# A change to a kernel

A Trainium2 kernel in raw Bass. Each change is traced through the code before it is run; then its result is given, and at the end why.

## The inputs

From the reference program:

~~~python
kernel_name = 'mk_seq_postln_d1_jaxref_r4_8657d5'
~~~

The reference program's inputs, by name, type and shape:

~~~text
L0_attn_x: float32 [1, 4096, 512]
L0_attn_w_qkv: float32 [512, 1536]
L0_attn_w_out: float32 [512, 512]
L0_attn_decay_param: float32 [16]
L0_ffn_gate_w: float32 [64, 512]
L0_ffn_gate_up_proj: float32 [64, 512, 384]
L0_ffn_down_proj: float32 [64, 192, 512]
L0_ffn_shared_gate_w: float32 [384, 512]
L0_ffn_shared_up_w: float32 [384, 512]
L0_ffn_shared_down_w: float32 [512, 384]
~~~

## The kernel

This version passes the check below. Parts that the changes do not touch are left out, as marked.

~~~python
from contextlib import ExitStack
import numpy as np
import concourse.bass as bass
from concourse import mybir
F32 = mybir.dt.float32
F32R = mybir.dt.float32r
BF16 = mybir.dt.bfloat16
U32 = mybir.dt.uint32
ALU = mybir.AluOpType
ACT = mybir.ActivationFunctionType
AX = mybir.AxisListType
P = 128
HEADS = 16
TOP_K = 6
CAP = 128
HALF = 32
BIG = 1 << 19
LOWEST, HIGHEST = -3.0e38, 3.0e38
EPS_NORM = 1e-5
EPS_DEN = 1e-6
class Map:
    def __init__(self, nc, start, end):
        self.nc, self.at, self.end = nc, start, end
    def place(self, name, shape, dt=F32):
        size = int(np.prod(shape[1:])) * (2 if dt == BF16 else 4)
        offset = self.at
        self.at += (size + 31) // 32 * 32
        assert self.at <= self.end, (name, self.at, self.end)
        return self.nc.alloc_sbuf_tensor_at(name, shape, dt, offset=offset)
def three(a_hi, a_lo, b_hi, b_lo):
    return [(a_hi, b_hi), (a_hi, b_lo), (a_lo, b_hi)]
def build(nc, x, x_t, w_qkv, w_out, decay_param, gate_t, w_gu, w_down, sg_t, su_t, sd_t, out):
    T, D = x.shape
    E, _, _, GU = w_gu.shape
    I = GU // 2
    SI = sg_t.shape[1]
    BT = 512
    NB = T // BT
    NJ = BT // P
# ... lines 40 to 55 stand in the diff
    table_dram = nc.dram_tensor("slot_table", (SLOTS, 1), U32, kind="Internal").ap()
    table_v = table_dram.rearrange("(s e) w -> s (e w)", e=E)
    wq_v = w_qkv.rearrange("(k p) n -> p k n", p=P)
    start, end = (nc.sbuf_base + 31) // 32 * 32, nc.sbuf_usable_end
    both = Map(nc, start, end)
    ident = both.place("ident", [P, P])
    minus_half = both.place("minus_half", [P, 1])
    table_sb = both.place("table_sb", [P, E], U32)
    stats = both.place("stats", [P, 6])
    mv = [both.place(f"mv{i}", [P, 2]) for i in range(4)]
    rstd = [both.place(f"rstd{i}", [P, 1]) for i in range(4)]
    shift = [both.place(f"shift{i}", [P, 1]) for i in range(4)]
    FRING = 8
    fin_sum, fin_mean, fin_square, fin_rstd, fin_shift = [both.place(f"fin_{s}", [P, FRING])
# ... lines 70 to 76 stand in the diff
    x_stage = [att.place(f"x_stage{i}", [P, BT]) for i in range(2)]
    x_hi = [att.place(f"x_hi{i}", [P, KC, BT], F32R) for i in range(2)]
    x_lo = [att.place(f"x_lo{i}", [P, KC, BT], F32R) for i in range(2)]
    projected_end = att.at
    e_sb = [att.place(f"e{i}", [P, BT]) for i in range(2)]
    relu_sb = att.place("relu", [P, BT])
    phi_k = att.place("phi_k", [P, BT])
    kv = att.place("kv", [P, BT])
    run_k = att.place("run_k", [P, BT])
    run_kv = att.place("run_kv", [P, BT])
    phi_q = att.place("phi_q", [P, BT])
    qk = [att.place(f"qk{i}", [P, BT]) for i in range(KC + 1)]
    wout_hi = att.place("wout_hi", [P, KC, D], F32R)
    wout_lo = att.place("wout_lo", [P, KC, D], F32R)
    gate_sb = att.place("gate_sb", [P, KC, E])
    before = att.place("before", [P, P], BF16)
    not_before = att.place("not_before", [P, P], BF16)
    ones = att.place("ones", [P, P], BF16)
    head_cols = att.place("head_cols", [P, KC, 2, HEADS])
    head_send = att.place("head_send", [P, KC, P], F32R)
    expert_no = att.place("expert_no", [P, E], BF16)
    decay = att.place("decay", [P, KC])
    xres = [att.place(f"xres{i}", [P, D]) for i in range(2)]
    state = att.place("state", [P, KC, 2])
    num_at = att.at
    num = [att.place(f"num{i}", [P, BT]) for i in range(KC + 2)]
    att_hi = att.place("att_hi", [P, KC, BT], F32R)
    att_lo = att.place("att_lo", [P, KC, BT], F32R)
    den = att.place("den", [P, P])
    rden = att.place("rden", [P, P])
# ... lines 107 to 131 left out
    slot_no = att.place("slot_no", [P, P])
    left_here = att.place("left_here", [P, 1])
    position = att.place("position", [P, TOP_K])
    table_f = att.place("table_f", [P, E])
    table_hot = att.place("table_hot", [P, E])
    over_num = Map(nc, num_at + 2 * 4 * BT, num_at + 4 * 4 * BT)
    expert_is = over_num.place("expert_is", [P, TOP_K, E], BF16)
    left_low = [over_num.place(f"left_low{i}", [P, TOP_K, E], BF16) for i in range(2)]
    left_high = [over_num.place(f"left_high{i}", [P, TOP_K, E], BF16) for i in range(2)]
    col_head = qk[KC][:, :]
    lane_head, lane_low, lane_junk = [num[KC + 1][:, i * P:(i + 1) * P] for i in range(3)]
    chunk = 3 * KC * P * 4
    half = KC * BT * 4
    hi_at, lo_at = both.at, both.at + KC * chunk
    xs_at = lo_at + KC * chunk
    x_at = xs_at + 2 * BT * 4
    over_lo = Map(nc, lo_at, xs_at)
    su_hi = over_lo.place("su_hi", [P, KC, SI], F32R)
    su_lo = over_lo.place("su_lo", [P, KC, SI], F32R)
    sg_lo = over_lo.place("sg_lo", [P, KC, SI], F32R)
    hid_lo = over_lo.place("hid_lo", [P, SC, BT], F32R)
    over_hi = Map(nc, hi_at, lo_at)
    x1t_lo = over_hi.place("x1t_lo", [P, KC, BT], F32R)
    sg_hi = over_hi.place("sg_hi", [P, KC, SI], F32R)
    hid_hi = over_hi.place("hid_hi", [P, SC, BT], F32R)
    silu_s = over_hi.place("silu_s", [P, BT])
    hid_s = over_hi.place("hid_s", [P, BT])
    tanh_s = Map(nc, xs_at, x_at).place("tanh_s", [P, BT])
    x1t_stage = Map(nc, x_at, x_at + half).place("x1t_stage", [P, KC, BT])
# ... lines 161 to 167 stand in the diff
    late = Map(nc, projected_end, kept_from)
# ... lines 169 to 175 stand in the diff
    xg = [late.place(f"xg{i}", [P, D + E]) for i in range(NXG - 2)]
    xgt_hi = [late.place(f"xgt_hi{i}", [P, KC, P], F32R) for i in range(2)]
    xgt_lo = [late.place(f"xgt_lo{i}", [P, KC, P], F32R) for i in range(2)]
    eo = [Map(nc, x_at + 2 * half - 4 * D, x_at + 2 * half).place("eo0", [P, D]),
          Map(nc, xs_at + 4 * BT, xs_at + 8 * BT).place("eo1", [P, D]),
          Map(nc, x_at + 4 * half - 4 * D, x_at + 4 * half).place("eo2", [P, D])]
# ... lines 182 to 195 stand in the diff
    fin_sb += [fin_map.place(f"fin{i}", [P, NJ, D]) for i in range(4, NFA)]
    odd_sb = [fin_map.place(f"odd{i}", [P, NJ, D]) for i in range(NFB)]
    squares = [Map(nc, x_at + 2 * half - 4 * D, x_at + 2 * half).place("squares0", [P, D]),
               Map(nc, x_at + 4 * half - 4 * D, x_at + 4 * half).place("squares1", [P, D])]
    NE, NEO = E, len(eo)
    PARTS = (1, 2, 0)
    stage_items = [("qkv", 0, 0), ("x", 2, 0), ("x", 3, 0)]
    stage_items += [("qkv", c, n) for c in range(KC) for n in range(3) if c + n]
    stage_items += [("out", k, 0) for k in range(KC)]
    NSTAGE = len(stage_items)
    qkv_staged = {(c, n): m + 1 for m, (kind, c, n) in enumerate(stage_items) if kind == "qkv"}
    x_staged = {c: m + 1 for m, (kind, c, n) in enumerate(stage_items) if kind == "x"}
    FIRST_SPLITS = 5
    STAGED_FROM = {}
    at_item = FIRST_SPLITS
    for c in range(KC):
        for n in range(3):
            many = 1 if c + 1 < KC or n < 2 else 2
            STAGED_FROM[c, n] = range(at_item, min(at_item + many, NSTAGE))
            at_item += many
    OUT = {(2, 2): 0, (3, 0): 1, (3, 1): 2, (3, 2): 3}
    DIVIDE = {(1, 0): 0, (1, 1): 1, (1, 2): 2, (2, 0): 3}
    def x_load_no(b, k):
        return k if b == 0 else 2 + (b - 1) * KC + k
    def tile_of(it, c):
        i = it * KC + c - 2 * KC + 1
        return i if 0 <= i < NT else None
    def divide_at(it, c, at):
        return DIVIDE[c, at] if (c, at) in DIVIDE and 0 <= it - 1 < NB else None
    def out_at(it, c, at):
        return (it - 1, OUT[c, at]) if (c, at) in OUT and 0 <= it - 1 < NB else None
    def sums_at(it, c, at):
        return c == 0 and at == 0 and 0 <= it - 1 < NB
    WARM = 26
    LAST = NT - NJ
    HOT = LAST - 1
    AMONG_LAST = 8
    done = AMONG_LAST
    BEFORE_EXPERTS = (1, 3, 1)
    HEAD = 2
    done += sum(BEFORE_EXPERTS)
    fills_of = []
    first_units, total = done, EARLY * UNITS + HEAD
    for e in range(NE):
        n = 0
        while done < total and (done - first_units) * NE < (e + 1) * (total - first_units):
            done += 1
            n += 1
        fills_of.append(n)
# ... lines 245 to 251 stand in the diff
        if i % UNITS >= 2 * SC:
            pair = i % UNITS - 2 * SC
            fin_order += [(EARLY + i // UNITS, j) for j in (2 * pair, 2 * pair + 1)]
        fin_order += [early.pop(0) for _ in range(EARLY_AFTER.get(i, 0))]
    fin_no = {tile: n for n, tile in enumerate(fin_order)}
    NFIN = len(fin_order)
    block_order = sorted(range(NB), key=lambda b: fin_no[b, 0])
    fin_place = {b: m for m, b in enumerate(block_order)}
    stores = [n for n in range(NFIN) if fin_order[n][1] % 2]
    def last_fin(m):
        return fin_no[block_order[m], NJ - 1]
    def odd_loads_ahead(n):
        return [m for m in range(NFB, NB) if n == min(k for k in stores if k >= last_fin(m - NFB) - 2)]
    def fin_loads_behind(n):
        return [m for m in range(NFA, NB) if n == min(k for k in stores if k >= last_fin(m - NFA) + 2)]
    eo_slot = [e % NEO for e in range(NE)]
    rows_take = {}
    with ExitStack() as ctx:
        def sem(name):
# ... lines 271 to 280 stand in the diff
        stage_in, x_in, xres_in = sems("stage_in", NJ), sems("x_in", 2), sems("xres_in", 2)
        x1_out, acc_out, x1t_out, score_out = sems("x1_out", NJ), sems("acc_out", NJ), sems("x1t_out", 2), sems("score_out", 2)
        scattered = sem("scattered")
        position_done, expert_is_done, hot_built, hot_mm, table_done = (
            sem("position_done"), sem("expert_is_done"), sem("hot_built"), sem("hot_mm"), sem("table_done"))
        SCALED, ROUNDED = 1, 2
        TABLE_READ, TABLE_TURNED, TABLE_JOINED = 1, 2, 3
        gu_in, dn_in, xg_in, rows_added = sems("gu_in", NG), sems("dn_in", ND), sems("xg_in", NXG), sems("rows_added", 2)
        zeroed, shared_out, x1t_in = sem("zeroed"), sems("shared_out", SET), sem("x1t_in")
        fin_in, odd_in, fin_out = sems("fin_in", NFA), sems("odd_in", NFB), sems("fin_out", NFA)
        consts = sem("consts")
        norm_done = sem("norm_done")
        EPS_ADDED, ROOTED, SHIFTED = 1, 2, 3
        fin_mean_done, fin_var_done, fin_rstd_done, fin_shift_done = (
            sem("fin_mean_done"), sem("fin_var_done"), sem("fin_rstd_done"), sem("fin_shift_done"))
        stage_hi, x_hi_done, exp_decay, phi_parts = sem("stage_hi"), sem("x_hi_done"), sem("exp_decay"), sem("phi_parts")
        state_done, rden_hi_done, att_hi_done, applied = sem("state_done"), sem("rden_hi_done"), sem("att_hi_done"), sem("applied")
        x1t_done, e_route_done, score_done = sem("x1t_done"), sem("e_route_done"), sem("score_done")
        logits_done, neg_max_done = sem("logits_done"), sem("neg_max_done")
        shared_hi_done, x1t_hi_done, tanh_done, hid_hi_done, rows_copied = (
            sem("shared_hi_done"), sem("x1t_hi_done"), sem("tanh_done"), sem("hid_hi_done"), sem("rows_copied"))
        fin_squared, fin_applied = sem("fin_squared"), sem("fin_applied")
        xgt_hi_done, wgu_hi_done, tanh_e_done, hid_et_done, eo_done = (
            sem("xgt_hi_done"), sem("wgu_hi_done"), sem("tanh_e_done"), sem("hid_et_done"), sem("eo_done"))
        stage_lo, x_lo_first, decay_done = sem("stage_lo"), sem("x_lo_first"), sem("decay_done")
        x_lo_done, num_done = sem("x_lo_done"), sem("num_done")
        phi_k_done, run_k_done, kv_done, run_kv_done = sem("phi_k_done"), sem("run_k_done"), sem("kv_done"), sem("run_kv_done")
        phi_q_done, qk_done, den_clipped, rden_done, rden_part_done, rden_lo_done = (
            sem("phi_q_done"), sem("qk_done"), sem("den_clipped"), sem("rden_done"), sem("rden_part_done"), sem("rden_lo_done"))
        low_mask_done, head_no_done, head_send_done = sem("low_mask_done"), sem("head_no_done"), sem("head_send_done")
# ... lines 311 to 318 left out
        xgt_lo_done, wgu_lo_done, silu_e_done, hid_e_done = sem("xgt_lo_done"), sem("wgu_lo_done"), sem("silu_e_done"), sem("hid_e_done")
# ... lines 320 to 324 left out
        xgt_mm, gu_mm, ht_mm, eo_mm = sem("xgt_mm"), sem("gu_mm"), sem("ht_mm"), sem("eo_mm")
# ... lines 326 to 329 left out
        for b in range(NB):
            for c in range(SC):
                freed += [(silu_done, SC * b + c + 1), (hid_s_done, SC * b + c + 1)]
# ... lines 333 to 335 left out
        def unit_take(b):
            return 3 * STEPS + b * (2 * SC + NJ)
        def x1_slot(i):
            return (NSTAGE + i) % NJ
        block = ctx.enter_context(nc.Block())
        @block.sync
        def _(sp):
# ... lines 343 to 346 left out
                    sp.wait_ge(stage_lo, m - NJ + 1)
                if kind == "qkv":
                    src = wq_v[:, :, PARTS[n] * D + c * P:PARTS[n] * D + (c + 1) * P]
                    sp.dma_start(buf[:, :].rearrange("p (k n) -> p k n", k=KC), src).then_inc(stage_in[m % NJ], 16)
                elif kind == "x":
                    sp.dma_start(buf[:, :], x_t[c * P:(c + 1) * P, 0:BT]).then_inc(stage_in[m % NJ], 16)
                else:
                    sp.dma_start(buf[:, :], w_out[c * P:(c + 1) * P, :]).then_inc(stage_in[m % NJ], 16)
            def stage_more(splits):
                for m in splits:
                    if m + NJ < NSTAGE:
                        stage_load(m + NJ)
            def load_x(b, k):
                n = x_load_no(b, k)
                if n in (2, 3):
                    sp.wait_ge(x_lo_first, n - 1)
                elif n > 3:
                    sp.wait_ge(x_lo_done, n - 3)
                src = x_t[k * P:(k + 1) * P, b * BT:(b + 1) * BT]
                sp.dma_start(x_stage[n % 2][:, :], src).then_inc(x_in[n % 2], 16)
            def load_xres(b, j):
                i = b * NJ + j
                if i >= 2:
                    sp.wait_ge(x1_added, i - 1)
                sp.dma_start(xres[i % 2][:, :], x[i * P:(i + 1) * P, :]).then_inc(xres_in[i % 2], 16)
            def load_gate_up(e):
                if e >= NG:
                    sp.wait_ge(gu_mm, e - NG + 1)
                sp.dma_start(wgu_buf[e % NG][:, :, :], w_gu[e]).then_inc(gu_in[e % NG], 16)
# ... lines 376 to 382 stand in the diff
            def set_sums(b):
                sp.wait_ge(rows_copied, NJ * (b + 1))
                dst = acc_dram[1][b * BT:(b + 1) * BT, :].rearrange("(j p) d -> p j d", p=P)
                sp.dma_start(dst, shared_rows[b][:, :, :]).then_inc(shared_out[b], 16)
            def store_turned(i):
                sp.wait_ge(x1t_done, i + 1)
                sp.dma_start(x1t_dram[i // NJ, :, :, i % NJ * P:(i % NJ + 1) * P], x1t_sb[i % 2][:, :, :]).then_inc(x1t_out[i % 2], 16)
            def store_x1(i):
                sp.wait_ge(applied, i + 1)
                sp.dma_start(x1_dram[i * P:(i + 1) * P, 0:D], x1_sb[x1_slot(i)][:, :]).then_inc(x1_out[x1_slot(i)], 16)
                sp.dma_start(acc_dram[0][i * P:(i + 1) * P, :], x1_sb[x1_slot(i)][:, :]).then_inc(acc_out[x1_slot(i)], 16)
            def store_score(i):
                sp.wait_ge(score_done, i + 1)
                sp.dma_start(x1_dram[i * P:(i + 1) * P, D:D + E], score[i % 2][:, :]).then_inc(score_out[i % 2], 16)
            def mix(it, c, at):
                tile = out_at(it, c, at)
                if tile and tile[1] + 2 < NJ:
                    load_xres(tile[0], tile[1] + 2)
            def step(it, c):
                tile, before_tile = tile_of(it, c), tile_of(it, c - 1)
                ahead = (it + 1) * KC + c + 2
                if (it, c) == (0, 0):
                    stage_more(STAGED_FROM[c, 0])
                if ahead < NB * KC:
                    load_x(ahead // KC, ahead % KC)
                if it == 0 and c:
                    stage_more(STAGED_FROM[c, 0])
                mix(it, c, 0)
                if it == 0:
# ... lines 412 to 462 left out
            for e in range(2, ND):
# ... lines 464 to 479 left out
            sp.wait_ge(shared_split, 2 + SC)
# ... lines 481 to 495 left out
            for e in range(NE):
                if e + NG < NE:
                    load_gate_up(e + NG)
                if e and e - 1 + ND < NE:
                    load_down(e - 1 + ND)
            def load_first(m):
                b = block_order[m]
                if m >= NFA:
                    sp.wait_ge(fin_out[m % NFA], 16 * NJ // 2 * (m // NFA))
                src = acc_dram[0][b * BT:(b + 1) * BT, :].rearrange("(j p) d -> p j d", p=P)
                sp.dma_start(fin_sb[m % NFA][:, :, :], src).then_inc(fin_in[m % NFA], 16)
            def load_odd(m):
                b = block_order[m]
                if m >= NFB:
                    sp.wait_ge(fin_added, last_fin(m - NFB) + 1)
                src = acc_dram[1][b * BT:(b + 1) * BT, :].rearrange("(j p) d -> p j d", p=P)
                sp.dma_start(odd_sb[m % NFB][:, :, :], src).then_inc(odd_in[m % NFB], 16)
            sp.wait_ge(eo_done, NE)
            sp.wait_ge(rows_added[0], 16 * NE // 2)
            sp.wait_ge(rows_added[1], 16 * NE // 2)
            for m in range(NFA):
                load_first(m)
                if m < NFB:
                    load_odd(m)
            for n in stores[:-1]:
# ... lines 521 to 525 left out
                sp.dma_start(dst, fin_sb[fin_place[b] % NFA][:, j - 1:j + 1, :]).then_inc(fin_out[fin_place[b] % NFA], 16)
                for m in fin_loads_behind(n):
                    load_first(m)
            b, slot = block_order[-1], (NB - 1) % NFA
# ... lines 530 to 532 left out
            for slot in range(NFA):
                halves = NJ // 2 * len(range(slot, NB, NFA)) + (1 if slot == (NB - 1) % NFA else 0)
                sp.wait_ge(fin_out[slot], 16 * halves)
        @block.scalar
        def _(act):
            def stage_split(m):
                kind, c, n = stage_items[m]
                act.wait_ge(stage_in[m % NJ], 16 * (m // NJ + 1))
                if kind == "qkv":
                    act.copy(wqkv_hi[:, 3 * c + n, :, :], x1_sb[m % NJ][:, :].rearrange("p (k n) -> p k n", k=KC)).then_inc(stage_hi, 1)
                elif kind == "x":
                    act.copy(x_hi[0][:, c, :], x1_sb[m % NJ][:, :]).then_inc(stage_hi, 1)
                else:
                    act.copy(wout_hi[:, c, :], x1_sb[m % NJ][:, :]).then_inc(stage_hi, 1)
            def split_x(b, k):
# ... lines 548 to 551 left out
                act.copy(x_hi[b % 2][:, k, :], x_stage[n % 2][:, :]).then_inc(x_hi_done, 1)
# ... lines 553 to 564 left out
            def split_att():
                while att_at[0] < divided[0]:
# ... lines 567 to 571 left out
                    act.copy(att_hi[:, n % KC, :], num[n % len(num)][:, :]).then_inc(att_hi_done, 1)
            def apply(n, buf):
                act.wait_ge(norm_done, 3 * n + SHIFTED)
                i = n % len(mv)
                act.activation(buf, buf, ACT.Identity, bias=shift[i][:, 0:1], scale=rstd[i][:, 0:1]).then_inc(applied, 1)
# ... lines 577 to 582 left out
            def scale_score(i):
# ... lines 584 to 587 left out
                act.activation(score[i % 2][:, :], e_route[:, :], ACT.Copy, scale=r_sum[:, 0:1]).then_inc(score_done, 1)
            def apply_x1(i):
                apply(i, x1_sb[x1_slot(i)][:, :])
            def copy_turned(i):
# ... lines 592 to 595 left out
                act.copy(x1t_sb[i % 2][:, :, :], turn_ps[:, :].rearrange("p (k t) -> p k t", k=KC)).then_inc(x1t_done, 1)
            def rden_high(b):
# ... lines 598 to 600 left out
                act.copy(rden_hi[:, :], rden[:, :]).then_inc(rden_hi_done, 1)
            def copy_logits(i):
# ... lines 603 to 606 left out
                act.copy(logits[:, 0:E], small_ps[:, 0:E]).then_inc(logits_done, 1)
                act.wait_ge(top_done, i + 1)
                act.activation(neg_max[:, :], top_v[:, 0:1], ACT.Copy, scale=-1.0).then_inc(neg_max_done, 1)
# ... lines 610 to 615 left out
            def split_shared(n, name, hi, view):
                act.wait_ge(shared_in, 16 * 3)
                act.wait_ge(q_mm, KC * (NB - 1) + n + 2)
                act.copy(hi[:, :, :], view[:, :, :]).then_inc(shared_hi_done, 1)
            def split_x1t(b):
                act.wait_ge(x1t_in, 16 * (b + 1))
                act.wait_ge(q_mm, KC * (NB - 1))
                if b:
                    act.wait_ge(u_mm, SC * b)
                for k in range(KC):
                    act.copy(x1t_hi[:, k, :], x1t_stage[:, k, :]).then_inc(x1t_hi_done, 1)
# ... lines 627 to 633 left out
            def unit():
                b, part = divmod(unit_at[0], UNITS)
                unit_at[0] += 1
                if part < 2 * SC:
                    c = part // 2
                    n = SC * b + c
                    if part % 2 == 0:
# ... lines 641 to 644 left out
                        act.activation(tanh_s[:, :], ps[:, :], ACT.Tanh, scale=0.5).then_inc(tanh_done, 1)
                        if part == 0 and b + 1 < NB:
                            load_x1t(b + 1)
                    else:
# ... lines 649 to 651 left out
                        act.copy(hid_hi[:, c, :], hid_s[:, :]).then_inc(hid_hi_done, 1)
                    return
                if part == 2 * SC and b + 1 < NB:
                    split_x1t(b + 1)
                pair = part - 2 * SC
                for j in (2 * pair, 2 * pair + 1) if b < EARLY else ():
# ... lines 658 to 666 left out
                    act.copy(shared_rows[b % len(shared_rows)][:, j, :], proj_ps[rows_take[b, j] % 3][:, :]).then_inc(rows_copied, 1)
            def step(it, c):
# ... lines 669 to 697 left out
                act.copy(state[:, c, 0:1], run_k[:, BT - 1:BT])
                act.wait_ge(run_kv_done, s + 1)
                act.copy(state[:, c, 1:2], run_kv[:, BT - 1:BT]).then_inc(state_done, 1)
# ... lines 701 to 712 left out
            act.activation(decay[:, :], decay[:, :], ACT.Exp, scale=-1.0).then_inc(exp_decay, 1)
# ... lines 714 to 737 left out
            unit()
            unit()
            apply_x1(LAST - 1)
            unit()
            copy_turned(LAST - 1)
            copy_logits(LAST - 1)
            apply_x1(LAST)
            copy_turned(LAST)
            scale_score(LAST - 1)
            apply_x1(LAST + 1)
            for i in range(LAST, NT):
                copy_logits(i)
                if i + 1 < NT:
                    copy_turned(i + 1)
                scale_score(i)
                if i + 2 < NT:
                    apply_x1(i + 2)
                unit()
            def split_rows(e):
                act.wait_ge(xgt_mm, e + 1)
                if e >= 2:
                    act.wait_ge(gu_mm, e - 1)
                act.copy(xgt_hi[e % 2][:, :, :], xg_ps[:, :].rearrange("p (k s) -> p k s", k=KC)).then_inc(xgt_hi_done, 1)
            def split_expert(e):
                act.wait_ge(gu_in[e % NG], 16 * (e // NG + 1))
                if e >= 2:
                    act.wait_ge(gu_mm, e - 1)
                act.copy(wgu_hi[e % 2][:, :, :], wgu_buf[e % NG][:, :, :]).then_inc(wgu_hi_done, 1)
            def scale_rows(e):
# ... lines 767 to 773 stand in the diff
            act.wait_ge(out_mm, NT)
            act.wait_ge(hot_mm, NT - HOT)
            act.wait_ge(scattered, 16 * TOP_K * HOT)
            for lane in range(2):
                act.wait_ge(x1t_out[lane], 16 * NT // 2)
            for lane in range(NJ):
                act.wait_ge(x1_out[lane], 16 * NT // NJ)
                act.wait_ge(acc_out[lane], 16 * NT // NJ)
            for e in range(2):
                split_expert(e)
            for _ in range(BEFORE_EXPERTS[1]):
                unit()
            split_rows(0)
            for _ in range(BEFORE_EXPERTS[2]):
                unit()
            for e in range(NE):
                act.wait_ge(gu_mm, e + 1)
                if e:
                    act.wait_ge(silu_e_done, e)
                act.activation(tanh_e[:, :], gu_ps[e % 2][:, 0:I], ACT.Tanh, scale=0.5).then_inc(tanh_e_done, 1)
                if e + 1 < NE:
                    split_rows(e + 1)
                if e + 2 < NE:
                    split_expert(e + 2)
                if e:
                    scale_rows(e - 1)
                for _ in range(fills_of[e]):
                    unit()
# ... lines 802 to 808 stand in the diff
                b, j = fin_order[n]
                return fin_sb[fin_place[b] % NFA][:, j, :]
            def square_tile(n):
                i = n % FRING
                act.wait_ge(fin_mean_done, n + 1)
                if n >= 2:
                    act.wait_ge(fin_squared, n - 1)
                act.activation(squares[n % 2][:, :], fin_rows(n), ACT.Square, bias=fin_mean[:, i:i + 1],
                               accum_out=fin_square[:, i:i + 1]).then_inc(fin_squared, 1)
            def apply_tile(n):
                i = n % FRING
                act.wait_ge(fin_shift_done, n + 1)
                act.activation(fin_rows(n), fin_rows(n), ACT.Identity, bias=fin_shift[:, i:i + 1],
                               scale=fin_rstd[:, i:i + 1]).then_inc(fin_applied, 1)
            def finish_tile():
                n = added[0]
                added[0] += 1
                if 1 <= n <= NFIN - 2:
                    square_tile(n - 1)
                if n >= 3:
                    apply_tile(n - 3)
            for i in range(HEAD, UNITS_LEFT):
                unit()
                if i % UNITS >= 2 * SC:
                    finish_tile()
                    finish_tile()
                for _ in range(EARLY_AFTER.get(i, 0)):
                    finish_tile()
            finish_tile()
        @block.vector
        def _(dve):
# ... lines 840 to 927 left out
            def head_masks():
                dve.wait_ge(consts, C_LANES)
                dve.scalar_tensor_tensor(out=lane_junk, in0=ident[:, :], scalar=1.0, in1=lane_head, op0=ALU.mult, op1=ALU.mult,
                                         accum_out=head_no[:, :]).then_inc(head_no_done, 1)
                dve.wait_ge(head_no_done, 1)
                dve.scalar_tensor_tensor(out=lane_junk, in0=ident[:, :], scalar=1.0, in1=lane_low, op0=ALU.mult, op1=ALU.mult,
# ... lines 934 to 989 left out
            def place(i):
                dve.wait_ge(before_mm, i + 1)
                dve.wait_ge(any_done, i + 1)
                if i:
                    dve.wait_ge(nearest_done, i)
                if i > HOT:
                    dve.wait_ge(expert_is_done, i - HOT)
                dve.tensor_tensor(before_end[:, :], any_choice[i % 2][:, :], count_ps[:, 0:E], ALU.mult).then_inc(placed_done, 1)
                dve.wait_ge(placed_done, i + 1)
                if i:
                    dve.wait_ge(slot_done, min(i, HOT))
                if i > HOT:
                    dve.wait_ge(position_done, 2 * (i - HOT - 1) + SCALED)
                dve.max(nearest[:, :], before_end[:, :]).then_inc(nearest_done, 1)
                dve.wait_ge(nearest_done, i + 1)
                if i >= HOT:
                    place_hot(i)
                    return
                dve.tensor_scalar(slot_of[:, i, :], nearest[:, 0:TOP_K], -1.0, float(BIG), ALU.mult, ALU.add).then_inc(slot_done, 1)
# ... lines 1009 to 1025 left out
            def join_sums(n):
                b, j = fin_order[n]
                m = fin_place[b]
                dve.wait_ge(fin_in[m % NFA], 16 * (m // NFA + 1))
                dve.wait_ge(odd_in[m % NFB], 16 * (m // NFB + 1))
                z = fin_sb[m % NFA][:, j, :]
                dve.tensor_tensor(z, odd_sb[m % NFB][:, j, :], z, ALU.add).then_inc(fin_joined, 1)
                joins[0] += 1
                return joins[0]
            def add_shared(n, shared, joined):
                b, j = fin_order[n]
                i = n % FRING
                z = fin_sb[fin_place[b] % NFA][:, j, :]
# ... lines 1039 to 1043 left out
            def finish_early(n):
# ... lines 1045 to 1051 left out
                z = fin_sb[m % NFA][:, j, :]
                dve.wait_ge(fin_in[m % NFA], 16 * (m // NFA + 1))
                dve.wait_ge(odd_in[m % NFB], 16 * (m // NFB + 1))
                if n >= FRING:
                    dve.wait_ge(fin_applied, n - FRING + 1)
                dve.scalar_tensor_tensor(out=z, in0=odd_sb[m % NFB][:, j, :], scalar=1.0, in1=z, op0=ALU.mult, op1=ALU.add,
                                         accum_out=fin_sum[:, i:i + 1]).then_inc(fin_added, 1)
            def finish_pair(n):
                joined = [join_sums(n), join_sums(n + 1)]
                for t in range(2):
# ... lines 1062 to 1064 left out
                    if n + 2 == NFIN:
                        dve.wait_ge(fin_added, n + t + 1)
                        norm(NT + t, fin_sb[fin_place[b] % NFA][:, j, :])
            unit_at = [0]
            def unit():
                b, part = divmod(unit_at[0], UNITS)
                unit_at[0] += 1
                if part < 2 * SC:
                    c = part // 2
                    n = SC * b + c
# ... lines 1075 to 1093 left out
                elif part == 2 * SC and b < EARLY:
# ... lines 1095 to 1219 left out
            for c in range(1, SC):
# ... lines 1221 to 1233 left out
            def split_rows(e):
# ... lines 1235 to 1237 left out
                dve.tensor_tensor(xgt_lo[e % 2][:, :, :], xg_ps[:, :].rearrange("p (k s) -> p k s", k=KC),
# ... lines 1239 to 1262 left out
            for e in range(NE):
                ps = gu_ps[e % 2]
                dve.wait_ge(tanh_e_done, e + 1)
                if e:
                    dve.wait_ge(hid_e_done, e)
                dve.scalar_tensor_tensor(out=silu_e[:, :], in0=tanh_e[:, :], scalar=1.0, in1=ps[:, 0:I],
# ... lines 1269 to 1272 left out
                dve.scalar_tensor_tensor(out=hid_e[e % 2][:, :], in0=silu_e[:, :], scalar=0.5, in1=ps[:, I:GU],
                                         op0=ALU.mult, op1=ALU.mult).then_inc(hid_e_done, 1)
# ... lines 1275 to 1281 left out
            for i in range(HEAD, UNITS_LEFT):
                unit()
                if i % UNITS >= 2 * SC:
                    finish_pair(added)
                    added += 2
                if i % UNITS == 2 * SC and EARLY + i // UNITS + 1 < NB:
                    split_x1t(EARLY + i // UNITS + 1)
                for _ in range(EARLY_AFTER.get(i, 0)):
                    finish_early(added)
                    added += 1
            for t, j in enumerate((NJ - 2, NJ - 1)):
                i = (NT + t) % len(mv)
                z = fin_sb[(NB - 1) % NFA][:, j, :]
# ... lines 1295 to 1297 left out
        def _(pool):
            per_chunk = P // HW
            pool.memset(ident[:, :], 0.0).then_inc(consts, 1)
            pool.wait_ge(consts, 1)
            pool.affine_select(out=ident[:, :], in_=ident[:, :], compare_op=ALU.not_equal, fill=1.0, base=0,
# ... lines 1303 to 1387 left out
            def gather(e):
                if e >= NXG:
                    pool.wait_ge(eo_done, e - NXG + 1)
                pool.indirect_dma_start(
                    xg[e % NXG][:, :], None, x1_dram, bass.IndirectOffsetOnAxis(table_sb[:, e:e + 1], 0),
                    bounds_check=T - 1, oob_is_err=False).then_inc(xg_in[e % NXG], 16)
            def add_rows(e):
                pool.wait_ge(eo_done, e + 1)
# ... lines 1396 to 1400 left out
                pool.indirect_dma_start(
                    acc_dram[e % 2], bass.IndirectOffsetOnAxis(table_sb[:, e:e + 1], 0), eo[eo_slot[e]][:, :], None,
# ... lines 1403 to 1425 left out
            def rstd_of(n):
                i = n % FRING
                at = slice(i, i + 1)
# ... lines 1429 to 1447 left out
        def _(pe):
            def chain(out_ap, products, first=True, final=True):
                for i, (a, b) in enumerate(products):
                    mm = pe.matmul(out_ap, a, b, start=first and i == 0, stop=final and i == len(products) - 1)
                return mm
            def project(s, it, c, n, done):
# ... lines 1454 to 1458 left out
                for k in range(KC):
# ... lines 1460 to 1463 left out
                    mm = chain(proj_ps[take % 3][:, :], three(wqkv_hi[:, i, k, :], wqkv_lo[:, i, k, :], x_hi[it % 2][:, k, :],
                                                             x_lo[it % 2][:, k, :]), first=k == 0, final=k == KC - 1)
                mm.then_inc(done, 1)
# ... lines 1467 to 1478 left out
            def out_rows(i):
                b, j = divmod(i, NJ)
                tok = slice(j * P, (j + 1) * P)
# ... lines 1482 to 1485 left out
                for k in range(KC):
                    pe.wait_ge(att_lo_done, KC * b + k + 1)
                    mm = chain(rows_ps[:, :], three(att_hi[:, k, tok], att_lo[:, k, tok], wout_hi[:, k, :], wout_lo[:, k, :]),
                               first=k == 0, final=k == KC - 1)
                mm.then_inc(out_mm, 1)
            def sums(b, gated):
# ... lines 1492 to 1497 left out
                for k in range(KC):
                    heads = head_cols[:, k, :, :].rearrange("p r h -> p (r h)")
                    for j in range(NJ):
                        mm = pe.matmul(small_ps[j * HALF:(j + 1) * HALF, 0:P], heads, qk[(b * KC + k) % len(qk)][:, j * P:(j + 1) * P],
                                       start=k == 0, stop=k == KC - 1)
                mm.then_inc(heads_mm, 1)
# ... lines 1504 to 1517 left out
            def table_add(i):
# ... lines 1519 to 1523 left out
                for k in range(TOP_K):
                    for part in parts:
                        first = n == 0 and k == 0 and part is parts[0]
                        mm = pe.matmul(hot_ps[:, 0:E], slot_is[n % 2][:, k, :], part[:, k, :], start=first, stop=True,
                                       skip_group_check=not first)
                mm.then_inc(hot_mm, 1)
            def turn_x1(i):
# ... lines 1531 to 1534 left out
                for k in range(KC):
                    mm = pe.transpose(turn_ps[:, k * P:(k + 1) * P], x1_sb[x1_slot(i)][:, k * P:(k + 1) * P], ident[:, :])
                mm.then_inc(turn_mm, 1)
            def gate(i, summed):
# ... lines 1539 to 1544 left out
                chain(small_ps[:, 0:E], [(x1t_sb[i % 2][:, k, :], gate_sb[:, k, :]) for k in range(KC)]).then_inc(score_mm, 1)
# ... lines 1546 to 1556 left out
            def unit():
                b, part = divmod(unit_at[0], UNITS)
                unit_at[0] += 1
                if part < 2 * SC:
                    c = part // 2
                    take = unit_take(b) + part
                    cols = slice(c * P, (c + 1) * P)
# ... lines 1564 to 1570 left out
                    chain(proj_ps[take % 3][:, :], products).then_inc(u_mm if part % 2 else g_mm, 1)
                    return
                pair = (2 * (part - 2 * SC), 2 * (part - 2 * SC) + 1)
                pe.wait_ge(shared_split, 2 + SC)
                for late_chunk in (False, True):
                    for j in pair:
                        take = rows_take[b, j]
                        tok = slice(j * P, (j + 1) * P)
                        chunks = [SC - 1] if late_chunk else range(SC - 1)
                        if not late_chunk:
                            pe.wait_ge(*freed[take - 3])
                        pe.wait_ge(hid_lo_done, SC * b + (SC if late_chunk else SC - 1))
# ... lines 1583 to 1585 left out
                        mm = chain(proj_ps[take % 3][:, :], products, first=not late_chunk, final=late_chunk)
                        if late_chunk:
                            mm.then_inc(down_mm, 1)
# ... lines 1589 to 1607 left out
            for _ in range(WARM):
                pe.transpose(turn_ps[:, 0:P], ident[:, :], ident[:, :])
# ... lines 1610 to 1629 left out
            unit()
            count_before(LAST - 2)
            out_rows(LAST)
            count_rest(LAST - 2)
            turn_x1(LAST - 1)
            out_rows(LAST + 1)
            gate(LAST - 1, 0)
            out_rows(LAST + 2)
            count_before(LAST - 1)
            turn_x1(LAST)
            out_rows(LAST + 3)
            count_rest(LAST - 1)
            for i in range(LAST, NT):
                gate(i, 0)
                if i + 1 < NT:
                    turn_x1(i + 1)
                unit()
                count_before(i)
                table_add(i - 1)
                count_rest(i)
            def turn_rows(e):
                pe.wait_ge(xg_in[e % NXG], 16 * (e // NXG + 1))
                if e:
                    pe.wait_ge(xgt_lo_done, e)
                for k in range(KC):
                    mm = pe.transpose(xg_ps[:, k * P:(k + 1) * P], xg[e % NXG][:, k * P:(k + 1) * P], ident[:, :])
                mm.then_inc(xgt_mm, 1)
            def down(e):
                pe.wait_ge(hid_et_done, e + 1)
# ... lines 1659 to 1665 stand in the diff
            for _ in range(BEFORE_EXPERTS[1]):
                unit()
            pe.wait_ge(x1t_done, NT)
            pe.wait_ge(table_done, TABLE_JOINED)
            pe.wait_ge(score_done, NT)
            turn_rows(0)
            for _ in range(BEFORE_EXPERTS[2]):
                unit()
            for e in range(NE):
# ... lines 1675 to 1681 stand in the diff
                chain(gu_ps[e % 2][:, 0:GU], products).then_inc(gu_mm, 1)
                if e + 1 < NE:
                    turn_rows(e + 1)
                if e:
                    down(e - 1)
                for _ in range(fills_of[e]):
                    unit()
# ... lines 1689 to 1696 stand in the diff
                unit()
def kernel(**inputs):
    import concourse.bacc as bacc
    from concourse.bass_utils import run_bass_kernel_spmd
    a = {name: np.asarray(v) for name, v in inputs.items()}
    x = a["L0_attn_x"]
# ... lines 1703 to 1711 stand in the diff
        "decay_param": decay, "gate_t": a["L0_ffn_gate_w"].T,
        "w_gu": gu, "w_down": down,
        "sg_t": a["L0_ffn_shared_gate_w"].T, "su_t": a["L0_ffn_shared_up_w"].T, "sd_t": a["L0_ffn_shared_down_w"].T,
    }
    arrays = {name: np.ascontiguousarray(v) for name, v in arrays.items()}
    nc = bacc.Bacc("TRN2", target_bir_lowering=False, num_devices=1)
    aps = {name: nc.dram_tensor(name, v.shape, mybir.dt.from_np(v.dtype), kind="ExternalInput").ap()
           for name, v in arrays.items()}
    out = nc.dram_tensor("out", (B * T, D), F32, kind="ExternalOutput").ap()
    build(nc, out=out, **aps)
    r = run_bass_kernel_spmd(nc, [arrays], core_ids=[0])
    return r.results[0]["out"].reshape(B, T, D)
~~~

## The check

Each version is built for the chip and then run in the instruction-level simulator with its race detector on. The run must end, and the outputs must be finite and agree with the reference within bounds. A version can fail by a data race, a semaphore race, a deadlock, NaN or inf, wrong values, a read of memory that it has not written, or a refusal by the build. The simulator fills memory that was never written with NaN and refuses most reads of bytes that still belong to an earlier tile. The race detector takes semaphore waits and drains, with what follows from them, as order. Queue order serves between TensorE's matmuls and transposes, except in the row-tile case below; on another engine it does not order a compute instruction's write after an earlier compute instruction's read, whatever the distance. It also counts as data races, when nothing orders them, two engines on one PSUM bank and 32-partition quadrant, reads included; two matmuls from different row tiles of one tiling mode into one bank and quadrant; and two Pool instructions in which different Q7 cores both read or both write the same 16 partitions, the cores being counted from each operand's start partition. A wait on an engine's compute instruction covers its earlier compute instructions. Most reads of SBUF or PSUM bytes last written under another tensor's name are refused, padding included.

## Change 1, to the kernel above

~~~diff
--- before.py
+++ after.py
@@ -40,16 +40,18 @@
     NT = T // P
     KC = D // P
     SC = SI // P
-    IH = I // 2
+    IB = I - P
+    DH = D // 2
+    DN = D + DH
     SLOTS = E * CAP
     HW = D // HEADS
-    TAIL = 4
+    TAIL = 3
     EARLY = NB - TAIL
     SET = 1
     NG, ND, NXG, AHEAD = 4, 3, 6, 4
     STEPS = NB * KC
     UNITS = 2 * SC + NJ // 2
-    assert SC < NJ and KC == NJ and SI == GU and NB % 2 == 0
+    assert SC < NJ and KC == NJ and SI == GU and NB % 2 == 0 and 2 * IB == P
     x1_dram = nc.dram_tensor("x1_rows", (T, D + E), F32, kind="Internal").ap()
     x1t_dram = nc.dram_tensor("x1_turned", (NB, P, KC, BT), F32, kind="Internal").ap()
     acc_dram = [nc.dram_tensor(f"acc_rows{i}", (T, D), F32, kind="Internal").ap() for i in range(2)]
@@ -70,7 +72,7 @@
                                                           for s in ("sum", "mean", "square", "rstd", "shift")]
     wgu_at = [both.at + 4 * i * KC * GU for i in range(2)]
     wgu_buf = [both.place(f"wgu{i}", [P, KC, GU]) for i in range(2)]
-    wdn_buf = [both.place(f"wdn{i}", [IH, 2, D]) for i in range(2)]
+    wdn_buf = [both.place(f"wdn{i}", [P, DN]) for i in range(2)]
     att = Map(nc, both.at, end)
     wqkv_hi = att.place("wqkv_hi", [P, 3 * KC, KC, P], F32R)
     wqkv_lo = att.place("wqkv_lo", [P, 3 * KC, KC, P], F32R)
@@ -161,7 +163,7 @@
     x1t_hi = Map(nc, x_at + 2 * half, x_at + 3 * half).place("x1t_hi", [P, KC, BT], F32R)
     sd_hi = Map(nc, x_at + half, x_at + 2 * half).place("sd_hi", [P, SC, D], F32R)
     sd_lo = Map(nc, x_at + 3 * half, x_at + 4 * half).place("sd_lo", [P, SC, D], F32R)
-    shared_stage = Map(nc, both.at - 2 * 4 * (KC * GU + 2 * D), both.at)
+    shared_stage = Map(nc, both.at - 2 * 4 * (KC * GU + DN), both.at)
     sg_stage = shared_stage.place("sg_stage", [P, KC, SI])
     su_stage = shared_stage.place("su_stage", [P, KC, SI])
     sd_stage = shared_stage.place("sd_stage", [P, SC, D])
@@ -169,7 +171,7 @@
     wgu_at += [late.at + 4 * i * KC * GU for i in range(NG - 2)]
     wgu_buf += [late.place(f"wgu{i}", [P, KC, GU]) for i in range(2, NG)]
     wgu_lo = [Map(nc, at, at + 4 * KC * GU).place(f"wgu_lo{i}", [P, KC, GU], F32R) for i, at in enumerate(wgu_at)]
-    wdn_buf += [late.place(f"wdn{i}", [IH, 2, D]) for i in range(2, ND)]
+    wdn_buf += [late.place(f"wdn{i}", [P, DN]) for i in range(2, ND)]
     assert late.at <= projected_end + 8 * 4 * BT
     shared_rows = [late.place(f"shared_rows{b}", [P, NJ, D]) for b in range(EARLY - SET)]
     late_rows_at = late.at
@@ -182,14 +184,14 @@
     tanh_e = late.place("tanh_e", [P, I])
     silu_e = late.place("silu_e", [P, I])
     hid_e = [late.place(f"hid_e{i}", [P, I]) for i in range(2)]
-    hid_et = [late.place(f"hid_et{i}", [IH, 2, P]) for i in range(2)]
+    hid_et = [late.place(f"hid_et{i}", [P, 2, P]) for i in range(2)]
     assert late.at <= kept_from
     late.end = end
     wgu_hi = [late.place(f"wgu_hi{i}", [P, KC, GU], F32R) for i in range(2)]
     xg += [late.place(f"xg{i}", [P, D + E]) for i in range(NXG - 2, NXG)]
-    fin_map = Map(nc, both.at - 2 * 4 * (KC * GU + 2 * D), both.at)
+    fin_map = Map(nc, both.at - 2 * 4 * (KC * GU + DN), both.at)
     fin_sb = [fin_map.place(f"fin{i}", [P, NJ, D]) for i in range(2)]
-    NFA, NFB = 6, 5
+    NFA, NFB = 6, 4
     fin_map = Map(nc, projected_end, projected_end + 8 * 4 * BT)
     fin_sb += [fin_map.place(f"fin{i}", [P, NJ, D]) for i in range(2, 4)]
     fin_map = Map(nc, late_rows_at, end)
@@ -245,7 +247,7 @@
     assert done == total
     early = [(b, j) for b in range(EARLY) for j in range(NJ)]
     UNITS_LEFT = TAIL * UNITS
-    EARLY_AFTER = {**{i: 1 for i in range(8, 14)}, **{i: 1 for i in range(16, 22)}, **{i: 1 for i in range(24, 28)}}
+    EARLY_AFTER = {**{i: 2 for i in range(8, 14)}, **{i: 1 for i in range(16, 20)}, **{i: 2 for i in range(20, 22)}}
     assert sum(EARLY_AFTER.values()) == len(early)
     fin_order = []
     for i in range(HEAD, UNITS_LEFT):
@@ -271,10 +273,12 @@
             return ctx.enter_context(nc.semaphore(name))
         def sems(name, n):
             return [sem(f"{name}{i}") for i in range(n)]
-        banks = [ctx.enter_context(nc.psum_tensor(f"bank{i}", [P, 512], F32)) for i in range(8)]
+        banks = [ctx.enter_context(nc.psum_tensor(f"bank{i}", [P, 512], F32)) for i in range(6)]
+        bank_pair = ctx.enter_context(nc.psum_tensor("bank_pair", [P, 2, 512], F32))
+        banks += [bank_pair[:, 0, :], bank_pair[:, 1, :]]
         proj_ps, turn_ps, rows_ps, small_ps, count_ps = banks[0:3], banks[3], banks[4], banks[5], banks[7]
         send_ps = [banks[6], banks[4]]
-        xg_ps, gu_ps, ht_ps, eo_ps = banks[3], banks[4:6], banks[6], banks[7]
+        xg_ps, gu_ps, eo_ps = banks[3], banks[4:6], bank_pair[:, :, 0:DH]
         hot_ps = banks[6]
         decay_in, gate_in, table_moved, shared_in = sem("decay_in"), sem("gate_in"), sem("table_moved"), sem("shared_in")
         TABLE_CLEARED, TABLE_IN = 16, 32
@@ -376,7 +380,7 @@
             def load_down(e):
                 if e >= ND:
                     sp.wait_ge(eo_mm, e - ND + 1)
-                sp.dma_start(wdn_buf[e % ND][:, :, :], w_down[e]).then_inc(dn_in[e % ND], 16)
+                sp.dma_start(wdn_buf[e % ND][:, :], w_down[e]).then_inc(dn_in[e % ND], 16)
             def clear_sums(b):
                 dst = acc_dram[1][b * BT:(b + 1) * BT, :].rearrange("(p r) (n w) -> p (r n) w", p=P, w=P)
                 sp.dma_start(dst, zeros[:, :].unsqueeze(1).to_broadcast([P, BT * D // P // P, P])).then_inc(zeroed, 16)
@@ -767,7 +771,7 @@
                 act.wait_ge(eo_mm, e + 1)
                 if e >= NEO:
                     act.wait_ge(rows_added[e % 2], 16 * ((e - NEO) // 2 + 1))
-                act.activation(eo[eo_slot[e]][:, :], eo_ps[:, :], ACT.Copy, scale=xg[e % NXG][:, D + e:D + e + 1]).then_inc(eo_done, 1)
+                act.activation(eo[eo_slot[e]][:, :].rearrange("p (h d) -> p h d", h=2), eo_ps, ACT.Copy, scale=xg[e % NXG][:, D + e:D + e + 1]).then_inc(eo_done, 1)
             for _ in range(BEFORE_EXPERTS[0]):
                 unit()
             act.wait_ge(rest_mm, NT)
@@ -802,7 +806,7 @@
                 act.wait_ge(ht_mm, e + 1)
                 if e >= 2:
                     act.wait_ge(eo_mm, e - 1)
-                act.copy(hid_et[e % 2][:, :, :], ht_ps[0:IH, 0:2 * P].rearrange("p (h s) -> p h s", h=2)).then_inc(hid_et_done, 1)
+                act.copy(hid_et[e % 2][:, :, :], gu_ps[e % 2][:, 0:2 * P].rearrange("p (h s) -> p h s", h=2)).then_inc(hid_et_done, 1)
             scale_rows(NE - 1)
             added = [0]
             def fin_rows(n):
@@ -1659,7 +1663,13 @@
                 pe.wait_ge(dn_in[e % ND], 16 * (e // ND + 1))
                 if e:
                     pe.wait_ge(eo_done, e)
-                chain(eo_ps[:, :], [(hid_et[e % 2][:, k, :], wdn_buf[e % ND][:, k, :]) for k in range(2)]).then_inc(eo_mm, 1)
+                w = wdn_buf[e % ND]
+                for h in range(2):
+                    pe.matmul(eo_ps[:, h, :], hid_et[e % 2][:, h, :], w[:, h * DH:(h + 1) * DH], start=True, stop=False)
+                for h in range(2):
+                    rows = slice((1 - h) * IB, (2 - h) * IB)
+                    mm = pe.matmul(eo_ps[:, h, :], hid_et[e % 2][rows, 1 - h, :], w[rows, D:DN], start=False, stop=True)
+                mm.then_inc(eo_mm, 1)
             for _ in range(BEFORE_EXPERTS[0]):
                 unit()
             table_add(NT - 1)
@@ -1675,7 +1685,7 @@
                 pe.wait_ge(xgt_lo_done, e + 1)
                 pe.wait_ge(wgu_lo_done, e + 1)
                 if e >= 2:
-                    pe.wait_ge(hid_e_done, e - 1)
+                    pe.wait_ge(hid_et_done, e - 1)
                 products = []
                 for k in range(KC):
                     products += three(xgt_hi[e % 2][:, k, :], xgt_lo[e % 2][:, k, :], wgu_hi[e % 2][:, k, :], wgu_lo[e % NG][:, k, :])
@@ -1689,8 +1699,8 @@
                 pe.wait_ge(hid_e_done, e + 1)
                 if e:
                     pe.wait_ge(hid_et_done, e)
-                for k in range(2):
-                    mm = pe.transpose(ht_ps[0:IH, k * P:(k + 1) * P], hid_e[e % 2][:, k * IH:(k + 1) * IH], ident[:, :])
+                for h in range(2):
+                    mm = pe.transpose(gu_ps[e % 2][:, h * P:(h + 1) * P], hid_e[e % 2][:, h * IB:h * IB + P], ident[:, :])
                 mm.then_inc(ht_mm, 1)
             down(NE - 1)
             for i in range(HEAD, UNITS_LEFT):
@@ -1703,9 +1713,11 @@
     B, T, D = x.shape
     rows = x.reshape(B * T, D)
     gu, down = a["L0_ffn_gate_up_proj"], a["L0_ffn_down_proj"]
-    experts, inner = gu.shape[0], down.shape[1] // 2
+    experts, half = gu.shape[0], D // 2
     gu = gu.reshape(experts, D // P, P, -1).transpose(0, 2, 1, 3)
-    down = down.reshape(experts, 2, inner, D).transpose(0, 2, 1, 3)
+    inner = down.shape[1] - P
+    ends = np.concatenate([down[:, :inner, half:], down[:, P:, :half]], axis=1)
+    down = np.concatenate([down[:, :P, :half], down[:, inner:, half:], ends], axis=2)
     decay = np.repeat(a["L0_attn_decay_param"], D // HEADS).reshape(D // P, P).T
     arrays = {
         "x": rows, "x_t": rows.T, "w_qkv": a["L0_attn_w_qkv"], "w_out": a["L0_attn_w_out"],
~~~

### Trace

1. The hunks, in order.
   - Constants: IH gives way to IB = I-P, DH = D/2, DN = D+DH. TAIL goes 4 to 3, and the assert adds 2*IB == P.
   - wdn_buf becomes [P, DN], two buffers in `both` and one in `late`. shared_stage and the first fin_map are resized with DN.
   - hid_et becomes [P, 2, P]; NFB goes 5 to 4; EARLY_AFTER is new.
   - PSUM: banks 6 and 7 become one tensor, bank_pair. eo_ps spans both, and ht_ps is gone.
   - load_down drops an index. scale_rows reads two banks. The hid_et copy reads gu_ps.
   - down() becomes four matmuls, two with K=64. The gu wait becomes hid_et_done. The hid_e transposes write gu_ps.
   - The host repacks w_down.

2. Sizes. KC == NJ = 512/128 = 4, so D = 512. 2*IB == 128 gives IB = 64, I = 192, GU = SI = 384, SC = 3, UNITS = 8, DH = 256, DN = 768. EARLY_AFTER sums to 12+4+4 = 20 = EARLY*4, so EARLY = 5 and NB = 8. Units: total = 5*8+2 = 42, and range(2, 24) gives 22, together 64 = 8*8.

3. Are the down products right? Host: ends rows 0..63 are down[0:64, 256:], and rows 64..127 are down[128:192, :256]. Device: hid_et[:,0] is hidden 0..127 and hid_et[:,1] is hidden 64..191 (`h * IB:h * IB + P`). For h=0: hidden 0..127 with columns 0..255, plus rows 64:128 of half 1 (hidden 128..191) with ends 64..127. For h=1: hidden 64..191 with columns 256..511, plus rows 0:64 of half 0 with ends 0..63. Each hidden row enters each column once.

4. Do the K=64 matmuls collide? h=0 uses row tile 64 into bank 6, h=1 uses row tile 0 into bank 7. Never two row tiles of that mode meet in one bank. Both operands start on the same partition, 64 or 0. The Trainium skill's page on TensorE says matmuls complete in program order, so the increment on the last one covers the pair. Each bank's group opens with its own start=True; the PSUM page limits its clear to that bank. M=128 sets bits in every quadrant, so the second matmul adds.

5. Transposes in gu_ps[e%2]: who still reads that bank? ACT tanh, then DVE silu and hid_e. PE waits `hid_e_done, e + 1`; DVE waited on tanh_e_done first, so all three reads are covered. The ACT copy waits ht_mm. For expert e+2, gu waits `hid_et_done, e - 1`, that is e+1 in the old numbering, so the copy is over. hid_et_done implies hid_e_done, so the removed wait is subsumed. First trip e=0: no wait needed. e=2: hid_et_done 1, given at the end of ACT trip 0, which needs ht_mm 1, issued in PE trip 0. No cycle.

6. eo_ps on banks 6 and 7: down(0) follows `table_done, TABLE_JOINED` and the transposes of expert 0 in PE order; each later down waits `eo_done, e`. ACT reads [P,2,256] and writes eo seen as [P,2,256]; shapes agree. Tensor names are consistent, since banks[6] and banks[7] are now views of bank_pair.

7. Space in `both`: shared_stage is 2*4*(1536+768) = 18432 bytes; its content is 3*6144 = 18432. Exact, and it covers wgu0, wgu1, wdn0, wdn1. fin0 and fin1 take 16384 of it. These fit.

8. `late`, in bytes from projected_end. wgu2 and wgu3: 0..12288. wdn2 is now 768*4 = 3072, so 12288..15360. `assert late.at <= projected_end + 8 * 4 * BT` is 15360 <= 16384: holds. The next line places shared_rows with no step to 16384, so shared_rows0 is 15360..23552. Formerly wdn2 took 2*512*4 = 4096, and shared_rows0 began at exactly 16384. Four shared_rows end at 48128. The kept_from limit stands in left-out lines; no total can be formed.

9. Who else lives below 16384? `fin_map = Map(nc, projected_end, projected_end + 8 * 4 * BT)` holds fin2 at 0..8192 and fin3 at 8192..16384. Is fin3 on top of shared_rows0? Bytes 15360..16384 belong to both: the upper half of fin3's row j=3, and columns 0..255 of shared_rows0's row j=0.

10. Are both live together? shared_rows has EARLY-SET = 4 slots, and ACT writes `shared_rows[b % len(shared_rows)][:, j, :]` for b < 5. Block 0 fills slot 0 and is stored by set_sums(0), since SET = 1. Block 4 then takes slot 4 % 4 = 0. Its copies are in units 38 and 39, run among the expert fills because 42 units are done by then. Nothing in the printed set_sums stores block 4: shared_out has one semaphore.

11. Finishing order: (5,0..3) is n 0..3; blocks 0, 1, 2 are n 4..15; block 6 is 16..19; block 3 is 20..23; block 4 is 24..27; block 7 is 28..31. block_order = 5,0,1,2,6,3,4,7. So m=3 is block 2 and goes to fin_sb[3] = fin3. SP issues load_first(3) in `for m in range(NFA)`, after `eo_done, NE`. That follows all of ACT's expert fills, so the DMA writes after block 4's rows were copied and before n=24 uses them.

12. At n=24, tile (4,0) needs its shared rows. The body of finish_early's shared branch is left out, but those rows exist only in shared_rows0, and add_shared takes such a `shared` operand. Columns 0..255 of row 0 were last written by the load of fin3, then by the work on tile n=15 in that row. The bytes read carry fin3's name. A race instead? ACT's copy precedes the DMA through eo_done; DVE waited fin_in[3] for n=12, and its wait for fin_applied 17 before n=24 covers the work on n=15. The order appears to hold, so this is a foreign read rather than a race.

13. Remaining places. Odd loads: m=4..7 at stores 1, 5, 9, 13 wait fin_added 4, 8, 12, 16, which depend only on blocks already loaded. load_first(6) and (7) sit at stores 5 and 9, behind the two stores of each slot. The fin and odd buffers after late_rows_at need 49152, reaching 97280, under the former 98304. No deadlock is seen.

14. Weighing. The matmul packing, bank pairing and waits hold. The certain fault is the 1024-byte overlap of fin3 with shared_rows0, live for block 4. The forecast is a refused read of bytes that belong to another tensor; failing that, wrong values in tile (4,0). A refusal over kept_from is possible but unseen.

Verdict before the run: it reads memory that it has not written, or goes out of bounds (chance of passing: 7 in 100).

### Result

The version read memory that it had not written, or went out of bounds.

~~~text
RuntimeError: Attempt to read data for sbuf tensor shared_rows0_183 (id: 140) accessed memory that's potentially conflicting with
  - fin3_211 (line 29, 
~~~

## Trying a fix

Steps 8 to 12 found it: `shared_rows0_183` (id: 140) is the tensor being read, `fin3_211` the conflicting one; the message is cut at "(line 29, ". `shared_rows` must start at the 16384 boundary that `fin_map` assumes, so `late` needs an explicit step there.

~~~diff
--- before.py
+++ after.py
@@ -174,4 +174,5 @@
     wdn_buf += [late.place(f"wdn{i}", [P, DN]) for i in range(2, ND)]
     assert late.at <= projected_end + 8 * 4 * BT
+    late.at = projected_end + 8 * 4 * BT
     shared_rows = [late.place(f"shared_rows{b}", [P, NJ, D]) for b in range(EARLY - SET)]
     late_rows_at = late.at
~~~

With the step, `fin3` ends at 16384 where `shared_rows0` begins, so block 4 keeps its rows. Everything placed later in `late` moves up 1024 bytes; the last odd buffer ends at 98304, as before the change. The risks are the `kept_from` assert, whose limit is not printed, and a race of `xg` or `wgu_hi` with attention buffers whose waits are left out. The first `late` total, about 71 KB, likely fits. Chance of passing: 77 in 100.

The patched version passed the check.

The run confirms that `late` still fits under `kept_from` and that the raised buffers bring no race; the patched version was not run on a chip. The patch cures the fault. It gives up 1024 bytes of `late`, no overlap in time and no part of the change. "must start at the 16384 boundary" is too narrow: a start above it would also keep clear of `fin3`. That the total fits under `kept_from` was a guess at left-out lines, marked likely.

## Why change 1 failed

The rule that decides the case comes from the check: most reads of SBUF or PSUM bytes last written under another tensor's name are refused, this one among them. Before the change, `wdn2` took 4096 bytes, so `wgu2`, `wgu3` and `wdn2` summed to exactly 16384 and the regions met without overlap. The `<=` assert did not demand that sum. By the code a chip would add tile (2,3)'s data to columns 0 to 255 of tile (4,0): wrong output, not run.

The trace in hindsight. The verdict was right, and by the real cause. Steps 8 to 12 hold, and they decide the case.

Step 12 rested on left-out lines for the read of the shared rows; the message confirms a read of `shared_rows0` against `fin3`, though it names no tile. Step 8's open doubt about `kept_from` is settled: the build accepted the failing version, and the patched version, 1024 bytes further on, passed. No second fault showed.

To carry over. When a buffer shrinks in a map whose next tensor must not start below a boundary that another map also uses, recompute that start in bytes: an assert with `<=` keeps the first buffers below the boundary, but does not keep the next one above it.
